# A change to a kernel

A Trainium2 kernel in Tile for eight cores. Each change is traced through the code before it is run; then its result is given, and at the end why.

## The inputs

From the reference program:

~~~python
kernel_name = 'mk_macaron_d1_jaxref_r8_b7d470'
_drawn_inputs = setup_float32
def setup_float32(seed: int=0):
    np.random.seed(seed)
    _w = jnp.asarray
    def _L0_attn_setup():
        import jax, jax.numpy as jnp
        import numpy as np
        B, T, C = (4, 512, 128)
        H = 16
        D = C // H
        W_SCALE = 0.02
        key = jax.random.key(0)
        ks = jax.random.split(key, 9)
        inp = {'x': jax.random.normal(ks[0], (B, T, C), dtype=jnp.float32)}
        for i, nm in enumerate(['q', 'k', 'v', 'o']):
            inp[f'W{nm}'] = jax.random.normal(ks[1 + i], (C, C), dtype=jnp.float32) * W_SCALE
            inp[f'b{nm}'] = jnp.zeros((C,), dtype=jnp.float32)
        return inp
    _L0_attn_in = _L0_attn_setup()
    def _L0_ffn_setup():
        import jax, jax.numpy as jnp
        import numpy as np
        E = 8
        K = 2
        CAP_FACTOR = 1.0
        key = jax.random.key(0)
        k0, k1, k2, k3 = jax.random.split(key, 4)
        B, S, M, H = (4, 256, 128, 512)
        x = jax.random.normal(k0, (B, S, M), jnp.float32)
        wg = jax.random.normal(k1, (M, E), jnp.float32) * 0.02
        w1 = jax.random.normal(k2, (E, M, H), jnp.float32) * 0.02
        b1 = jnp.zeros((E, H), jnp.float32)
        w2 = jax.random.normal(k3, (E, H, M), jnp.float32) * 0.02
        b2 = jnp.zeros((E, M), jnp.float32)
        return {'x': x, 'wg': wg, 'w1': w1, 'b1': b1, 'w2': w2, 'b2': b2}
    _L0_ffn_in = _L0_ffn_setup()
    _d = {'L0_attn_x': _L0_attn_in['x'], 'L0_attn_Wq': _L0_attn_in['Wq'], 'L0_attn_bq': _L0_attn_in['bq'], 'L0_attn_Wk': _L0_attn_in['Wk'], 'L0_attn_bk': _L0_attn_in['bk'], 'L0_attn_Wv': _L0_attn_in['Wv'], 'L0_attn_bv': _L0_attn_in['bv'], 'L0_attn_Wo': _L0_attn_in['Wo'], 'L0_attn_bo': _L0_attn_in['bo'], 'L0_ffn_wg': _L0_ffn_in['wg'], 'L0_ffn_w1': _L0_ffn_in['w1'], 'L0_ffn_b1': _L0_ffn_in['b1'], 'L0_ffn_w2': _L0_ffn_in['w2'], 'L0_ffn_b2': _L0_ffn_in['b2']}
    _x0 = _d['L0_attn_x']
    _d['L0_attn_x'] = jax.random.normal(jax.random.fold_in(jax.random.key(0), 1), (8, 512, 128), dtype=_x0.dtype)
    del _x0
    return _d
def setup_float32(seed=0):
    import zlib
    import numpy as np
    out = dict(_drawn_inputs(seed))
    spreads = {'L0_attn_bq': (0.0, 2.0),
     'L0_attn_bk': (0.0, 2.0),
     'L0_attn_bv': (0.0, 0.369),
     'L0_attn_bo': (0.0, 0.1),
     'L0_ffn_b1': (0.0, 0.381),
     'L0_ffn_b2': (0.0, 0.1)}
    factors = {'L0_attn_Wq': 37.826, 'L0_attn_Wk': 23.844, 'L0_attn_Wv': 8.0}
    for name, (base, spread) in spreads.items():
        noise = np.random.default_rng([zlib.crc32(name.encode()), seed]).standard_normal(out[name].shape)
        drawn = base * np.exp(spread * noise) if base else spread * noise
        out[name] = jnp.asarray(drawn.astype(out[name].dtype))
    for name, factor in factors.items():
        out[name] = (out[name] * factor).astype(out[name].dtype)
    return out
def setup_inputs():
    return {k: jnp.asarray(v).astype(jnp.bfloat16) for k, v in setup_float32(0).items()}
~~~

## The kernel

This version passes the check below.

~~~python
import ml_dtypes
import numpy as np
import concourse.bass as bass
from concourse import mybir
from concourse.kernels.custom_comms.mesh import tile_mesh_allgather_device
BF = mybir.dt.bfloat16
F32 = mybir.dt.float32
ALU = mybir.AluOpType
ACTF = mybir.ActivationFunctionType
AX = mybir.AxisListType
GROUPS = [list(range(8))]
CAP = 1024.0
def input_shard_spec():
    return {"L0_attn_x": (("core_a", "core_b", "hbm"), None, None)}
def bc(ap, axis, n):
    a = ap.unsqueeze(axis)
    shape = list(a.shape)
    shape[axis] = n
    return a.to_broadcast(shape)
def kernel(tc, ins, outs):
    nc = tc.nc
    x, out = ins["L0_attn_x"], outs[0]
    p = np.arange(128)
    ident = np.eye(128)
    lstr = (p[:, None] < p[None, :]).astype(np.float64)
    blk16 = ((p[:, None] // 8) == np.arange(16)[None, :]).astype(np.float64)
    bmask = ((p[:, None] // 8) == (p[None, :] // 8)).astype(np.float64)
    fold = np.eye(128)
    fold[127, :] = -1.0
    fold[:, 127] = 0.0
    ctab = nc.inline_tensor(
        np.concatenate([ident, fold, lstr, bmask, blk16], 1).astype(ml_dtypes.bfloat16), name="ctab"
    )
    lt = np.zeros((8, 8, 128), np.float32)
    for me in range(8):
        lt[me, :me, :] = 1.0
    ltab = nc.inline_tensor(lt.astype(ml_dtypes.bfloat16), name="ltab")
    with (
        tc.sbuf_pool(name="const", bufs=1) as cp,
        tc.sbuf_pool(name="work", bufs=1) as wp,
        tc.sbuf_pool(name="hp", bufs=5) as hp,
        tc.sbuf_pool(name="prp", bufs=4) as prp,
        tc.psum_pool(name="pu", bufs=4) as pu,
        tc.psum_pool(name="py", bufs=2) as py,
        tc.psum_pool(name="pm", bufs=2) as pm,
    ):
        x_bf = cp.tile([128, 4, 128], BF, name="x_bf")
        xr = x[:, :, :].rearrange("b (p j) c -> p (b j) c", p=128)
        ct = cp.tile([128, 528], BF, name="ct")
        wg = cp.tile([128, 8], BF, name="wg")
        w1r = cp.tile([128, 8, 512], BF, name="w1r")
        w1 = cp.tile([128, 8, 512], BF, name="w1")
        w2 = cp.tile([128, 8, 4, 128], BF, name="w2")
        wraw = cp.tile([128, 4, 128], BF, name="wraw")
        w1v = ins["L0_ffn_w1"][:, :, :].rearrange("e c h -> c e h")
        w2v = ins["L0_ffn_w2"][:, :, :].rearrange("e (p k) c -> p e k c", k=4)
        nc.sync.dma_start(out=x_bf[:, 0:2, :], in_=xr[:, 0:2, :])
        nc.scalar.dma_start(out=x_bf[:, 2:4, :], in_=xr[:, 2:4, :])
        nc.sync.dma_start(out=ct[:], in_=ctab[:, :])
        nc.scalar.dma_start(out=wg[:], in_=ins["L0_ffn_wg"][:, :])
        nc.scalar.preload_act_table_set("natural_log_exp_and_others")
        for e in (slice(0, 1), slice(1, 2), slice(2, 4), slice(4, 6), slice(6, 8)):
            nc.sync.dma_start(out=w1r[:, e, :], in_=w1v[:, e, :])
        idn, fld, lst, bm, b16 = ct[:, 0:128], ct[:, 128:256], ct[:, 256:384], ct[:, 384:512], ct[:, 512:528]
        pid = nc.gpsimd.partition_id()
        lme = cp.tile([8, 128], BF, name="lme")
        nc.gpsimd.dma_start(out=lme[:], in_=ltab[bass.ds(pid, 1), :, :].rearrange("o r p -> (o r) p"))
        b2s = cp.tile([8, 128], BF, name="b2s")
        nc.sync.dma_start(out=w1[127:128, :, :], in_=ins["L0_ffn_b1"][:, :].unsqueeze(0))
        nc.sync.dma_start(out=b2s[:], in_=ins["L0_ffn_b2"][:, :])
        nc.sync.dma_start(out=w2[:, 0:2, :, :], in_=w2v[:, 0:2, :, :])
        bkv = cp.tile([2, 256], BF, name="bkv")
        nc.gpsimd.memset(bkv[:, 0:128], 1.0)
        nc.gpsimd.memset(bkv[:, 128:256], 0.0)
        bq2 = cp.tile([2, 128], BF, name="bq2")
        nc.gpsimd.memset(bq2[:], 1.0)
        bo = cp.tile([1, 128], BF, name="bo")
        hold = cp.tile([1, 32], BF, name="hold")
        def late_loads(cnt):
            nc.sync.dma_start(out=hold[:], in_=cnt)
            nc.sync.dma_start(out=w2[:, 2:4, :, :], in_=w2v[:, 2:4, :, :])
            nc.sync.dma_start(out=w2[:, 4:8, :, :], in_=w2v[:, 4:8, :, :])
            for i, n in enumerate("qkvo"):
                nc.sync.dma_start(out=wraw[:, i, :], in_=ins["L0_attn_W" + n][:, :])
            nc.sync.dma_start(out=bkv[0:1, 0:128], in_=ins["L0_attn_bk"][:].unsqueeze(0))
            nc.sync.dma_start(out=bkv[0:1, 128:256], in_=ins["L0_attn_bv"][:].unsqueeze(0))
            nc.sync.dma_start(out=bq2[0:1, :], in_=ins["L0_attn_bq"][:].unsqueeze(0))
            nc.sync.dma_start(out=bo[:], in_=ins["L0_attn_bo"][:].unsqueeze(0))
        junk = cp.tile([128, 512], BF, name="junk")
        nc.vector.memset(junk[:], 1.0)
        one2 = cp.tile([2, 512], BF, name="one2")
        nc.vector.memset(one2[:], 1.0)
        onec = cp.tile([128, 1], BF, name="onec")
        nc.vector.memset(onec[:], 1.0)
        one8 = cp.tile([8, 128], BF, name="one8")
        nc.vector.memset(one8[:], 1.0)
        epsr = cp.tile([1, 8], BF, name="epsr")
        for e in range(8):
            nc.vector.memset(epsr[:, e : e + 1], -1e-7 * e)
        e127 = cp.tile([1, 128], BF, name="e127")
        nc.vector.memset(e127[:], 0.0)
        nc.vector.memset(e127[:, 127:128], 1.0)
        epst = cp.tile([128, 1], F32, name="epst")
        nc.vector.memset(epst[:], 1e-5)
        neg1 = cp.tile([128, 1], F32, name="neg1")
        nc.vector.memset(neg1[:], -1.0)
        H0, H1 = slice(0, 2), slice(2, 4)
        xnf = []
        for i in range(2):
            t = wp.tile([128, 4, 128], BF, name="xnf%d" % i)
            nc.gpsimd.memset(t[:, :, 127:128], 1.0)
            xnf.append(t)
        class Norm:
            def __init__(self, xin, xn, tg, ncol):
                self.xin, self.xn, self.tg, self.ncol = xin, xn, tg, ncol
                self.st = wp.tile([128, 4, 6], F32, name="st" + tg)
                self.mv = wp.tile([128, 4, 2], F32, name="mv" + tg)
                self.lg = wp.tile([128, 4], F32, name="lg" + tg)
                self.rs = wp.tile([128, 4], F32, name="rs" + tg)
                self.xt = wp.tile([128, 4, 128], BF, name="xt" + tg)
            def stats(self, js):
                for j in range(js.start, js.stop):
                    nc.vector.bn_stats(self.st[:, j, :], self.xin[:, j, :])
                for j in range(js.start, js.stop):
                    nc.vector.bn_aggr(self.mv[:, j, :], self.st[:, j, :])
                nc.scalar.activation(self.lg[:, js], self.mv[:, js, 1], ACTF.Ln, bias=epst[:])
                nc.scalar.activation(self.rs[:, js], self.lg[:, js], ACTF.Exp, scale=-0.5)
            def normalise(self, js, pool=False):
                for j in range(js.start, js.stop):
                    eng = nc.gpsimd if pool and j == js.stop - 1 else nc.vector
                    eng.tensor_scalar(
                        self.xn[:, j, 0 : self.ncol], self.xin[:, j, 0 : self.ncol],
                        self.mv[:, j, 0:1], self.rs[:, j : j + 1], ALU.subtract, ALU.mult,
                    )
            def transpose(self, js, on_act=False):
                n = js.stop - js.start
                tp = pm.tile([128, n, 128], BF, name="tp", tag="m")
                for j in range(js.start, js.stop):
                    nc.tensor.transpose(tp[:, j - js.start, :], self.xn[:, j, :], idn)
                if on_act:
                    nc.scalar.activation(self.xt[:, js, :], tp[:], ACTF.Copy)
                else:
                    nc.vector.tensor_copy(self.xt[:, js, :], tp[:])
            def apply(self, js, on_act=False):
                self.normalise(js)
                self.transpose(js, on_act)
        class Ffn:
            def __init__(self, xin, nrm, tg, res, dve_relu):
                self.xin, self.xt, self.tg, self.res = xin, nrm.xt, tg, res
                self.w1k = w1[:].rearrange("c e (p k) -> c e k p", k=4)
                self.hs = {}
                self.first = []
                self.dve_relu = dve_relu
                self.ys = {}
                self.mx = wp.tile([128, 4, 8], F32, name="mx" + tg)
                self.acc = wp.tile([128, 4, 128], F32, name="acc" + tg)
                self.lps = None
            def logits(self, js):
                if self.lps is None:
                    self.lps = pm.tile([128, 4, 8], F32, name="lps" + self.tg, tag="m")
                for j in range(js.start, js.stop):
                    nc.tensor.matmul(self.lps[:, j, :], lhsT=self.xt[:, j, :], rhs=wgf[:, 0:8], start=True, stop=False)
                    nc.tensor.matmul(self.lps[:, j, :], lhsT=self.xt[:, j, :], rhs=wgf[:, 8:16], start=False, stop=True)
                for j in range(js.start, js.stop):
                    nc.vector.max(self.mx[:, j, :], self.lps[:, j, :])
            def counts(self):
                tg, mx = self.tg, self.mx
                M = wp.tile([128, 4, 2, 8], BF, name="M" + tg)
                self.M = M
                nc.vector.tensor_tensor(M[:], bc(self.lps[:], 2, 2), bc(mx[:, :, 0:2], 3, 8), ALU.is_equal)
                Mf = M[:].rearrange("p j k e -> p j (k e)")
                self.Mf = Mf
                cps = pm.tile([1, 2, 16], F32, name="cps", tag="m")
                for i in range(2):
                    nc.tensor.matmul(cps[:], lhsT=onec[:], rhs=Mf[:, 2 * i : 2 * i + 2, :], start=(i == 0), stop=(i == 1))
                cnt = wp.tile([1, 32], BF, name="cnt" + tg)
                nc.vector.tensor_copy(cnt[:], cps[:].rearrange("p i f -> p (i f)"))
                every = wp.tile([8, 32], BF, name="every" + tg)
                self.every, self.cnt = every, cnt
                with tc.collective(replica_groups=GROUPS, shared_outs=[every[:]], sems=1) as cc:
                    (recv,) = cc.sems
                    inc = cc.remote_dma_broadcast_einops(
                        every[:], cnt[:], remote_sem=recv, repeat="R p f -> S (R p) f"
                    )
                    cc.wait_inc(recv, inc, acquire=[every[:]])
            def ratio(self):
                tg, mx = self.tg, self.mx
                self.d = wp.tile([128, 4], F32, name="d" + tg)
                self.ex = wp.tile([128, 4], F32, name="ex" + tg)
                nc.vector.tensor_tensor(self.d[:], mx[:, :, 1], mx[:, :, 0], ALU.subtract)
                nc.scalar.activation(self.ex[:], self.d[:], ACTF.Exp)
            def weights(self):
                tg, d, ex = self.tg, self.d, self.ex
                g = wp.tile([128, 4, 2], F32, name="g" + tg)
                nc.vector.tensor_scalar(d[:], ex[:], 1.0, 2.0, ALU.add, ALU.mult)
                nc.vector.reciprocal(g[:, :, 0], d[:])
                nc.vector.tensor_tensor(g[:, :, 1], g[:, :, 0], ex[:], ALU.mult)
                self.MG = wp.tile([128, 4, 2, 8], F32, name="MG" + tg)
                nc.vector.tensor_tensor(self.MG[:], self.M[:], bc(g[:], 3, 8), ALU.mult)
            def positions(self):
                Mf = self.Mf
                self.pos = pm.tile([128, 4, 16], F32, name="pos", tag="m")
                for j in range(4):
                    nc.tensor.matmul(self.pos[:], lhsT=lst, rhs=bc(Mf[:, j, :], 1, 4), start=(j == 0), stop=False)
                for j in range(3):
                    nc.tensor.matmul(self.pos[:, j + 1 : 4, :], lhsT=idn, rhs=bc(Mf[:, j, :], 1, 3 - j), start=False, stop=False)
            def gates(self):
                tg, every, pos = self.tg, self.every, self.pos
                for i in range(2):
                    nc.tensor.matmul(pos[:], lhsT=lme[:], rhs=bc(every[:, 16 * i : 16 * i + 16], 1, 4), start=False, stop=False)
                    nc.tensor.matmul(
                        pos[:, :, 8:16], lhsT=one8[:], rhs=bc(every[:, 16 * i : 16 * i + 8], 1, 4), start=False, stop=(i == 1)
                    )
                V = wp.tile([128, 4, 16], F32, name="V" + tg)
                nc.vector.scalar_tensor_tensor(
                    V[:], pos[:], CAP, self.MG[:].rearrange("p j k e -> p j (k e)"), ALU.is_lt, ALU.mult
                )
                self.G = wp.tile([128, 4, 8], F32, name="G" + tg)
                nc.vector.tensor_tensor(self.G[:], V[:, :, 0:8], V[:, :, 8:16], ALU.add)
                self.Gb = wp.tile([128, 4, 8], BF, name="Gb" + tg)
                nc.vector.tensor_tensor(self.Gb[:], V[:, :, 0:8], V[:, :, 8:16], ALU.add)
            def bias2a(self):
                gtp = pm.tile([8, 4, 128], F32, name="gtp", tag="m")
                for j in range(4):
                    nc.tensor.matmul(gtp[:, j, :], lhsT=self.Gb[:, j, :], rhs=idn, start=True, stop=True)
                self.gt = wp.tile([8, 4, 128], BF, name="gt" + self.tg)
                nc.scalar.activation(self.gt[:], gtp[:], ACTF.Copy)
            def bias2b(self):
                bps = pm.tile([128, 4, 128], F32, name="bps", tag="m")
                for j in range(4):
                    nc.tensor.matmul(bps[:, j, :], lhsT=self.gt[:, j, :], rhs=b2s[:], start=True, stop=True)
                nc.vector.tensor_tensor(self.acc[:], bps[:], self.xin[:], ALU.add)
            def up(self, u):
                hf, e = u // 8, u % 8
                h = hp.tile([128, 4, 256], BF, name="h", tag="h")
                self.hs[u] = h
                rhs = self.xt[:, 2 * hf : 2 * hf + 2, :].rearrange("c j t -> c (j t)")
                for a in range(2):
                    ps = pu.tile([128, 2, 256], F32, name="ups", tag="u")
                    for k in range(2):
                        nc.tensor.matmul(ps[:, k, :], lhsT=self.w1k[:, e, 2 * a + k, :], rhs=rhs, start=True, stop=True)
                    if a == 1 and u in self.dve_relu:
                        nc.vector.tensor_scalar(h[:, 2:4, :], ps[:], 0.0, None, ALU.max)
                    else:
                        nc.scalar.activation(h[:, 2 * a : 2 * a + 2, :], ps[:], ACTF.Relu)
            def down(self, u):
                hf, e = u // 8, u % 8
                y = py.tile([128, 2, 128], F32, name="y", tag="y")
                self.ys[u] = y
                for j in range(2):
                    for k in range(4):
                        nc.tensor.matmul(
                            y[:, j, :], lhsT=self.hs[u][:, k, 128 * j : 128 * j + 128], rhs=w2[:, e, k, :],
                            start=(k == 0), stop=(k == 3),
                        )
            def combine(self, u):
                hf, e = u // 8, u % 8
                js = slice(2 * hf, 2 * hf + 2)
                y = self.ys[u]
                if e >= (6 if hf == 0 else 5):
                    for i in range(2):
                        j = 2 * hf + i
                        nc.vector.scalar_tensor_tensor(
                            (self.res if e == 7 else self.acc)[:, j, :], y[:, i, :], self.G[:, j, e : e + 1],
                            self.acc[:, j, :], ALU.mult, ALU.add,
                        )
                else:
                    pr = prp.tile([128, 2, 128], F32, name="pr", tag="pr")
                    nc.vector.tensor_tensor(pr[:], y[:], bc(self.G[:, js, e], 2, 128), ALU.mult)
                    if u <= 1:
                        self.first.append(pr)
                    else:
                        self.gather(js, pr)
            def gather(self, js, pr):
                nc.gpsimd.tensor_tensor(self.acc[:, js, :], self.acc[:, js, :], pr[:], ALU.add)
            def run(self, hook):
                for u in range(16):
                    if u != 0:
                        self.up(u)
                    hook(u, 0)
                    if u == 0:
                        self.weights()
                        self.positions()
                    if u == 1:
                        self.gates()
                    if u >= 2:
                        self.down(u - 2)
                        if u == 4:
                            self.bias2b()
                            for pr in self.first:
                                self.gather(H0, pr)
                        self.combine(u - 2)
                    if u == 2:
                        self.bias2a()
                    hook(u, 1)
                for u in (14, 15):
                    if u == 15:
                        hook(u, 2)
                    self.down(u)
                    self.combine(u)
        ENG = {mybir.EngineType.SP, mybir.EngineType.PE, mybir.EngineType.Activation, mybir.EngineType.DVE}
        with tc.manual_schedule(engines=ENG):
            def keep_warm(n):
                warm = py.tile([128, 512], F32, name="warm", tag="y")
                for i in range(n):
                    nc.tensor.matmul(warm[:], lhsT=junk[:, 0:128], rhs=junk[:], start=True, stop=True)
            def tick_over(n):
                warm = py.tile([128, 512], F32, name="warm", tag="y")
                for i in range(n):
                    nc.tensor.matmul(warm[:, 0:128], lhsT=junk[:, 0:128], rhs=junk[:, 0:128], start=True, stop=True)
            keep_warm(6)
            n1 = Norm(x_bf, xnf[0], "1", 127)
            n1.stats(H0)
            n1.stats(H1)
            wgp = pm.tile([128, 8], F32, name="wgp", tag="m")
            nc.tensor.matmul(wgp[:], lhsT=e127[:], rhs=epsr[:], start=True, stop=False)
            nc.tensor.matmul(wgp[:], lhsT=fld, rhs=wg[:], start=False, stop=True)
            tick_over(4)
            wgf = cp.tile([128, 16], BF, name="wgf")
            x1 = wp.tile([128, 4, 128], F32, name="x1")
            f1 = Ffn(x_bf, n1, "1", x1, (8, 10, 12, 14, 15))
            def fold_w1(e, on_act):
                wps = pm.tile([128, 512], F32, name="wps", tag="m")
                nc.tensor.matmul(wps[:], lhsT=fld, rhs=w1r[:, e, :], start=True, stop=True)
                if on_act:
                    nc.scalar.activation(w1[0:127, e, :], wps[0:127, :], ACTF.Copy)
                else:
                    nc.vector.tensor_copy(w1[0:127, e, :], wps[0:127, :])
            n1.normalise(H0)
            n1.normalise(H1)
            nc.vector.tensor_copy(wgf[:, 0:8], wgp[:])
            nc.vector.tensor_tensor(wgf[:, 8:16], wgp[:], wgf[:, 0:8], ALU.subtract)
            n1.transpose(H0, True)
            tick_over(3)
            fold_w1(0, True)
            n1.transpose(H1)
            tick_over(4)
            f1.logits(H0)
            fold_w1(1, True)
            f1.logits(H1)
            f1.ratio()
            f1.up(0)
            f1.counts()
            late_loads(f1.cnt[:])
            tick_over(6)
            def fold_rest(u):
                if u <= 5:
                    fold_w1(u + 2, False)
            xn2 = wp.tile([128, 4, 128], BF, name="xn2")
            n2 = Norm(x1, xn2, "2", 128)
            xt2 = n2.xt
            fq = wp.tile([128, 512], BF, name="fq")
            eq = wp.tile([128, 512], F32, name="eq")
            rq = wp.tile([128, 512], F32, name="rq")
            fk = wp.tile([128, 4, 128], BF, name="fk")
            ek = wp.tile([128, 4, 128], F32, name="ek")
            rk = wp.tile([128, 4, 128], F32, name="rk")
            vv = wp.tile([128, 4, 144], BF, name="vv")
            nc.gpsimd.memset(vv[:, :, 128:144], 1.0)
            wt = cp.tile([128, 4, 128], BF, name="wt")
            def prep_attn():
                wps = pm.tile([128, 4, 128], BF, name="wtp", tag="m")
                for i in range(4):
                    nc.tensor.transpose(wps[:, i, :], wraw[:, i, :], idn)
                nc.scalar.activation(wt[:], wps[:], ACTF.Copy)
            kq = {}
            def project(js, pools):
                kp, vp, qp = (p.tile([128, 2, 128], F32, name="kvq", tag=t) for p, t in pools)
                for j in range(js.start, js.stop):
                    i = j - js.start
                    nc.tensor.matmul(kp[:, i, :], lhsT=one2[:, 0:128], rhs=bkv[:, 0:128], start=(i == 0), stop=False)
                    nc.tensor.matmul(vp[:, i, :], lhsT=one2[:, 0:128], rhs=bkv[:, 128:256], start=(i == 0), stop=False)
                nc.tensor.matmul(qp[:], lhsT=bq2[:], rhs=one2[:, 0:256], start=True, stop=False)
                kq[js.start] = kp, vp, qp[:].rearrange("c j t -> c (j t)")
            def project2(js):
                kp, vp, qp = kq[js.start]
                for w, y in ((1, kp), (2, vp)):
                    for j in range(js.start, js.stop):
                        i = j - js.start
                        nc.tensor.matmul(y[:, i, :], lhsT=xt2[:, j, :], rhs=wt[:, w, :], start=False, stop=(i == 1))
                nc.tensor.matmul(qp, lhsT=wt[:, 0, :], rhs=xt2[:, js, :].rearrange("c j t -> c (j t)"), start=False, stop=True)
            def phi_k1(js):
                kp, vp, qp = kq[js.start]
                nc.vector.tensor_scalar(rk[:, js, :], kp[:], 1.0, None, ALU.min)
                nc.scalar.activation(ek[:, js, :], rk[:, js, :], ACTF.Exp, bias=neg1[:])
            def phi_k2(js):
                nc.vector.tensor_tensor(fk[:, js, :], ek[:, js, :], kq[js.start][0][:], ALU.max)
            def copy_v(js):
                nc.scalar.activation(vv[:, js, 0:128], kq[js.start][1][:], ACTF.Copy)
            def phi_q1(js):
                qp = kq[js.start][2]
                ts = slice(128 * js.start, 128 * js.stop)
                nc.scalar.activation(rq[:, ts], qp, ACTF.Relu, bias=1.0, scale=-1.0)
                nc.scalar.activation(eq[:, ts], rq[:, ts], ACTF.Exp, scale=-1.0)
            def phi_q2(js):
                ts = slice(128 * js.start, 128 * js.stop)
                nc.vector.tensor_tensor(fq[:, ts], eq[:, ts], kq[js.start][2], ALU.max)
            spun = {}
            def spin(n):
                if "t" not in spun:
                    spun["t"] = pm.tile([128, 512], F32, name="spun", tag="m")
                for i in range(n):
                    nc.tensor.matmul(spun["t"][:, 0:128], lhsT=junk[:, 0:128], rhs=junk[:, 0:128], start=True, stop=True)
            def hook1(u, ph):
                if ph == 0:
                    fold_rest(u)
                    return
                if u == 6:
                    prep_attn()
                if u == 9:
                    n2.stats(H0)
                if u == 10:
                    n2.normalise(H0)
                if u == 11:
                    n2.transpose(H0)
                if ph == 2:
                    project(H0, ((pu, "u"), (pu, "u"), (pu, "u")))
                    project2(H0)
                    phi_k1(H0)
                    copy_v(H0)
                    phi_q1(H0)
            f1.run(hook1)
            n2.stats(H1)
            phi_k2(H0)
            project(H1, ((py, "y"), (py, "y"), (pu, "u")))
            spin(10)
            n2.normalise(H1, True)
            phi_q2(H0)
            spin(10)
            n2.transpose(H1, True)
            spin(5)
            project2(H1)
            phi_k1(H1)
            copy_v(H1)
            phi_k2(H1)
            phi_q1(H1)
            spin(12)
            kv = pu.tile([128, 144], F32, name="kv", tag="u")
            for j in range(4):
                nc.tensor.matmul(kv[:], lhsT=fk[:, j, :], rhs=vv[:, j, :], start=(j == 0), stop=(j == 3))
            kvm = wp.tile([128, 144], BF, name="kvm")
            nc.vector.tensor_tensor(kvm[:], kv[:], ct[:, 384:528], ALU.mult)
            phi_q2(H1)
            spin(4)
            o = wp.tile([128, 4, 128], BF, name="o")
            den = wp.tile([128, 4, 16], F32, name="den")
            rden = wp.tile([128, 4, 16], F32, name="rden")
            ot = wp.tile([128, 4, 128], BF, name="ot")
            x2 = wp.tile([128, 4, 128], F32, name="x2")
            n3 = Norm(x2, xnf[1], "3", 127)
            x3 = wp.tile([128, 4, 128], BF, name="x3")
            f2 = Ffn(x2, n3, "3", x3, (3, 5, 7, 9, 11, 13, 15))
            nps, aps, otp = {}, {}, {}
            def numden(js):
                nps[js.start] = pu.tile([128, 2, 144], F32, name="nps", tag="u")
                for i in range(2):
                    j = js.start + i
                    nc.tensor.matmul(
                        nps[js.start][:, i, :], lhsT=fq[:, 128 * j : 128 * j + 128], rhs=kvm[:],
                        start=True, stop=True,
                    )
            def divide(js):
                np_ = nps[js.start]
                nc.vector.tensor_scalar(den[:, js, :], np_[:, :, 128:144], 1e-6, None, ALU.max)
                nc.vector.reciprocal(rden[:, js, :], den[:, js, :])
                nc.vector.tensor_tensor(
                    o[:, js, :].rearrange("p j (h e) -> p j h e", h=16),
                    np_[:, :, 0:128].rearrange("p j (h e) -> p j h e", h=16),
                    bc(rden[:, js, :], 3, 8),
                    ALU.mult,
                )
            def out_bias(js):
                aps[js.start] = py.tile([128, 2, 128], F32, name="aps", tag="y")
                for i in range(2):
                    nc.tensor.matmul(
                        aps[js.start][:, i, :], lhsT=one2[0:1, 0:128], rhs=bo[:], start=(i == 0), stop=False
                    )
            def turn(js):
                otp = pm.tile([128, 2, 128], BF, name="otp", tag="m")
                for i in range(2):
                    nc.tensor.transpose(otp[:, i, :], o[:, js.start + i, :], idn)
                nc.scalar.activation(ot[:, js, :], otp[:], ACTF.Copy)
            def out_proj(js):
                for i in range(2):
                    nc.tensor.matmul(
                        aps[js.start][:, i, :], lhsT=ot[:, js.start + i, :], rhs=wt[:, 3, :], start=False, stop=(i == 1)
                    )
                nc.vector.tensor_tensor(x2[:, js, :], aps[js.start][:], x1[:, js, :], ALU.add)
            numden(H0)
            numden(H1)
            out_bias(H0)
            out_bias(H1)
            divide(H0)
            spin(8)
            turn(H0)
            divide(H1)
            spin(5)
            out_proj(H0)
            turn(H1)
            n3.stats(H0)
            spin(5)
            out_proj(H1)
            n3.normalise(H0, True)
            spin(12)
            n3.transpose(H0, True)
            n3.stats(H1)
            spin(6)
            f2.logits(H0)
            f2.up(0)
            n3.normalise(H1, True)
            n3.transpose(H1)
            f2.logits(H1)
            f2.ratio()
            f2.counts()
            spun.clear()
            ov = out[:, :, :].rearrange("r (p j) c -> p r j c", p=128)
            def send(js):
                got = cp.tile([128, 8, 256], BF, name="got%d" % js.start)
                tile_mesh_allgather_device(
                    tc, got[:], x3[:, js, :].rearrange("p j c -> p (j c)"), "R p f -> S p R f", replica_groups=GROUPS
                )
                nc.sync.dma_start(out=ov[:, :, js, :], in_=got[:].rearrange("p r (j c) -> p r j c", j=2))
            def hook2(u, ph):
                if ph == 1 and u == 10:
                    send(H0)
            f2.run(hook2)
            send(H1)
~~~

## The check

Each version is built for the chip and then run in the instruction-level simulator with its race detector on. The run must end, and the outputs must be finite and agree with the reference within bounds. A version can fail by a data race, a semaphore race, a deadlock, NaN or inf, wrong values, a read of memory that it has not written, or a refusal by the build. The simulator fills memory that was never written with NaN and refuses most reads of bytes that still belong to an earlier tile. Tile gives a tile its slot at its first write; tiles of one tag take their slots in the order in which the code first writes them, while other ready work may be reordered; a deadlock over slots is found when the kernel is built.

## Change 1, to the kernel above

~~~diff
--- before.py
+++ after.py
@@ -38,7 +38,7 @@
     with (
         tc.sbuf_pool(name="const", bufs=1) as cp,
         tc.sbuf_pool(name="work", bufs=1) as wp,
-        tc.sbuf_pool(name="hp", bufs=5) as hp,
+        tc.sbuf_pool(name="hp", bufs=6) as hp,
         tc.sbuf_pool(name="prp", bufs=4) as prp,
         tc.psum_pool(name="pu", bufs=4) as pu,
         tc.psum_pool(name="py", bufs=2) as py,
@@ -105,6 +105,8 @@
         neg1 = cp.tile([128, 1], F32, name="neg1")
         nc.vector.memset(neg1[:], -1.0)
         H0, H1 = slice(0, 2), slice(2, 4)
+        G3, Q2, Q3 = slice(0, 3), slice(2, 3), slice(3, 4)
+        UNITS = [(js, e) for js in (H0, Q2, Q3) for e in range(8)]
         xnf = []
         for i in range(2):
             t = wp.tile([128, 4, 128], BF, name="xnf%d" % i)
@@ -118,18 +120,18 @@
                 self.lg = wp.tile([128, 4], F32, name="lg" + tg)
                 self.rs = wp.tile([128, 4], F32, name="rs" + tg)
                 self.xt = wp.tile([128, 4, 128], BF, name="xt" + tg)
-            def stats(self, js):
+            def stats(self, js, src=None):
                 for j in range(js.start, js.stop):
-                    nc.vector.bn_stats(self.st[:, j, :], self.xin[:, j, :])
+                    nc.vector.bn_stats(self.st[:, j, :], self.xin[:, j, :] if src is None else src[:, j - js.start, :])
                 for j in range(js.start, js.stop):
                     nc.vector.bn_aggr(self.mv[:, j, :], self.st[:, j, :])
                 nc.scalar.activation(self.lg[:, js], self.mv[:, js, 1], ACTF.Ln, bias=epst[:])
                 nc.scalar.activation(self.rs[:, js], self.lg[:, js], ACTF.Exp, scale=-0.5)
-            def normalise(self, js, pool=False):
+            def normalise(self, js, src=None):
                 for j in range(js.start, js.stop):
-                    eng = nc.gpsimd if pool and j == js.stop - 1 else nc.vector
-                    eng.tensor_scalar(
-                        self.xn[:, j, 0 : self.ncol], self.xin[:, j, 0 : self.ncol],
+                    x_j = self.xin[:, j, 0 : self.ncol] if src is None else src[:, j - js.start, 0 : self.ncol]
+                    nc.vector.tensor_scalar(
+                        self.xn[:, j, 0 : self.ncol], x_j,
                         self.mv[:, j, 0:1], self.rs[:, j : j + 1], ALU.subtract, ALU.mult,
                     )
             def transpose(self, js, on_act=False):
@@ -231,41 +233,44 @@
                     nc.tensor.matmul(bps[:, j, :], lhsT=self.gt[:, j, :], rhs=b2s[:], start=True, stop=True)
                 nc.vector.tensor_tensor(self.acc[:], bps[:], self.xin[:], ALU.add)
             def up(self, u):
-                hf, e = u // 8, u % 8
-                h = hp.tile([128, 4, 256], BF, name="h", tag="h")
+                js, e = UNITS[u]
+                n = js.stop - js.start
+                h = hp.tile([128, 4, 128 * n], BF, name="h", tag="h")
                 self.hs[u] = h
-                rhs = self.xt[:, 2 * hf : 2 * hf + 2, :].rearrange("c j t -> c (j t)")
-                for a in range(2):
-                    ps = pu.tile([128, 2, 256], F32, name="ups", tag="u")
-                    for k in range(2):
-                        nc.tensor.matmul(ps[:, k, :], lhsT=self.w1k[:, e, 2 * a + k, :], rhs=rhs, start=True, stop=True)
-                    if a == 1 and u in self.dve_relu:
-                        nc.vector.tensor_scalar(h[:, 2:4, :], ps[:], 0.0, None, ALU.max)
+                rhs = self.xt[:, js, :].rearrange("c j t -> c (j t)")
+                kk = 4 // n
+                for a in range(n):
+                    ps = pu.tile([128, kk, 128 * n], F32, name="ups", tag="u")
+                    for k in range(kk):
+                        nc.tensor.matmul(ps[:, k, :], lhsT=self.w1k[:, e, kk * a + k, :], rhs=rhs, start=True, stop=True)
+                    if a == n - 1 and u in self.dve_relu:
+                        nc.vector.tensor_scalar(h[:, kk * a : kk * a + kk, :], ps[:], 0.0, None, ALU.max)
                     else:
-                        nc.scalar.activation(h[:, 2 * a : 2 * a + 2, :], ps[:], ACTF.Relu)
+                        nc.scalar.activation(h[:, kk * a : kk * a + kk, :], ps[:], ACTF.Relu)
             def down(self, u):
-                hf, e = u // 8, u % 8
-                y = py.tile([128, 2, 128], F32, name="y", tag="y")
+                js, e = UNITS[u]
+                n = js.stop - js.start
+                y = py.tile([128, n, 128], F32, name="y", tag="y")
                 self.ys[u] = y
-                for j in range(2):
+                for j in range(n):
                     for k in range(4):
                         nc.tensor.matmul(
                             y[:, j, :], lhsT=self.hs[u][:, k, 128 * j : 128 * j + 128], rhs=w2[:, e, k, :],
                             start=(k == 0), stop=(k == 3),
                         )
             def combine(self, u):
-                hf, e = u // 8, u % 8
-                js = slice(2 * hf, 2 * hf + 2)
+                js, e = UNITS[u]
+                n = js.stop - js.start
                 y = self.ys[u]
-                if e >= (6 if hf == 0 else 5):
-                    for i in range(2):
-                        j = 2 * hf + i
+                if e >= 6:
+                    for i in range(n):
+                        j = js.start + i
                         nc.vector.scalar_tensor_tensor(
                             (self.res if e == 7 else self.acc)[:, j, :], y[:, i, :], self.G[:, j, e : e + 1],
                             self.acc[:, j, :], ALU.mult, ALU.add,
                         )
                 else:
-                    pr = prp.tile([128, 2, 128], F32, name="pr", tag="pr")
+                    pr = prp.tile([128, n, 128], F32, name="pr", tag="pr")
                     nc.vector.tensor_tensor(pr[:], y[:], bc(self.G[:, js, e], 2, 128), ALU.mult)
                     if u <= 1:
                         self.first.append(pr)
@@ -273,31 +278,32 @@
                         self.gather(js, pr)
             def gather(self, js, pr):
                 nc.gpsimd.tensor_tensor(self.acc[:, js, :], self.acc[:, js, :], pr[:], ALU.add)
-            def run(self, hook):
-                for u in range(16):
-                    if u != 0:
-                        self.up(u)
-                    hook(u, 0)
-                    if u == 0:
-                        self.weights()
-                        self.positions()
-                    if u == 1:
-                        self.gates()
-                    if u >= 2:
-                        self.down(u - 2)
-                        if u == 4:
+            def run(self, n0, hook):
+                self.weights()
+                self.positions()
+                done = 0
+                def lower(upto):
+                    nonlocal done
+                    while done < 24 and done <= upto:
+                        self.down(done)
+                        if done == 2:
                             self.bias2b()
                             for pr in self.first:
                                 self.gather(H0, pr)
-                        self.combine(u - 2)
-                    if u == 2:
-                        self.bias2a()
-                    hook(u, 1)
-                for u in (14, 15):
-                    if u == 15:
-                        hook(u, 2)
-                    self.down(u)
-                    self.combine(u)
+                        self.combine(done)
+                        hook("down", done)
+                        if done == 0:
+                            self.bias2a()
+                        done += 1
+                for u in range(n0, 24):
+                    self.up(u)
+                    hook("up", u)
+                    if u == n0:
+                        self.gates()
+                    else:
+                        lower(min(u - 2, done) if u < 10 else u - 3)
+                hook("last", 23)
+                lower(23)
         ENG = {mybir.EngineType.SP, mybir.EngineType.PE, mybir.EngineType.Activation, mybir.EngineType.DVE}
         with tc.manual_schedule(engines=ENG):
             def keep_warm(n):
@@ -318,7 +324,7 @@
             tick_over(4)
             wgf = cp.tile([128, 16], BF, name="wgf")
             x1 = wp.tile([128, 4, 128], F32, name="x1")
-            f1 = Ffn(x_bf, n1, "1", x1, (8, 10, 12, 14, 15))
+            f1 = Ffn(x_bf, n1, "1", x1, (10, 13, 16, 19, 22))
             def fold_w1(e, on_act):
                 wps = pm.tile([128, 512], F32, name="wps", tag="m")
                 nc.tensor.matmul(wps[:], lhsT=fld, rhs=w1r[:, e, :], start=True, stop=True)
@@ -365,19 +371,20 @@
                 nc.scalar.activation(wt[:], wps[:], ACTF.Copy)
             kq = {}
             def project(js, pools):
-                kp, vp, qp = (p.tile([128, 2, 128], F32, name="kvq", tag=t) for p, t in pools)
-                for j in range(js.start, js.stop):
-                    i = j - js.start
+                n = js.stop - js.start
+                kp, vp, qp = (p.tile([128, n, 128], F32, name="kvq", tag=t) for p, t in pools)
+                for i in range(n):
                     nc.tensor.matmul(kp[:, i, :], lhsT=one2[:, 0:128], rhs=bkv[:, 0:128], start=(i == 0), stop=False)
                     nc.tensor.matmul(vp[:, i, :], lhsT=one2[:, 0:128], rhs=bkv[:, 128:256], start=(i == 0), stop=False)
-                nc.tensor.matmul(qp[:], lhsT=bq2[:], rhs=one2[:, 0:256], start=True, stop=False)
+                nc.tensor.matmul(qp[:], lhsT=bq2[:], rhs=one2[:, 0 : 128 * n], start=True, stop=False)
                 kq[js.start] = kp, vp, qp[:].rearrange("c j t -> c (j t)")
             def project2(js):
                 kp, vp, qp = kq[js.start]
                 for w, y in ((1, kp), (2, vp)):
                     for j in range(js.start, js.stop):
-                        i = j - js.start
-                        nc.tensor.matmul(y[:, i, :], lhsT=xt2[:, j, :], rhs=wt[:, w, :], start=False, stop=(i == 1))
+                        nc.tensor.matmul(
+                            y[:, j - js.start, :], lhsT=xt2[:, j, :], rhs=wt[:, w, :], start=False, stop=(j == js.stop - 1)
+                        )
                 nc.tensor.matmul(qp, lhsT=wt[:, 0, :], rhs=xt2[:, js, :].rearrange("c j t -> c (j t)"), start=False, stop=True)
             def phi_k1(js):
                 kp, vp, qp = kq[js.start]
@@ -391,6 +398,8 @@
                 qp = kq[js.start][2]
                 ts = slice(128 * js.start, 128 * js.stop)
                 nc.scalar.activation(rq[:, ts], qp, ACTF.Relu, bias=1.0, scale=-1.0)
+            def phi_qe(js):
+                ts = slice(128 * js.start, 128 * js.stop)
                 nc.scalar.activation(eq[:, ts], rq[:, ts], ACTF.Exp, scale=-1.0)
             def phi_q2(js):
                 ts = slice(128 * js.start, 128 * js.stop)
@@ -401,46 +410,62 @@
                     spun["t"] = pm.tile([128, 512], F32, name="spun", tag="m")
                 for i in range(n):
                     nc.tensor.matmul(spun["t"][:, 0:128], lhsT=junk[:, 0:128], rhs=junk[:, 0:128], start=True, stop=True)
-            def hook1(u, ph):
-                if ph == 0:
-                    fold_rest(u)
-                    return
-                if u == 6:
-                    prep_attn()
-                if u == 9:
-                    n2.stats(H0)
-                if u == 10:
-                    n2.normalise(H0)
-                if u == 11:
-                    n2.transpose(H0)
-                if ph == 2:
-                    project(H0, ((pu, "u"), (pu, "u"), (pu, "u")))
-                    project2(H0)
-                    phi_k1(H0)
-                    copy_v(H0)
-                    phi_q1(H0)
-            f1.run(hook1)
-            n2.stats(H1)
-            phi_k2(H0)
-            project(H1, ((py, "y"), (py, "y"), (pu, "u")))
-            spin(10)
-            n2.normalise(H1, True)
-            phi_q2(H0)
-            spin(10)
-            n2.transpose(H1, True)
-            spin(5)
-            project2(H1)
-            phi_k1(H1)
-            copy_v(H1)
-            phi_k2(H1)
-            phi_q1(H1)
+            x1h = wp.tile([128, 4, 128], BF, name="x1h")
+            x1l = wp.tile([128, 4, 128], BF, name="x1l")
+            def split(js):
+                nc.gpsimd.tensor_copy(x1h[:, js, :], x1[:, js, :])
+                nc.gpsimd.tensor_tensor(x1l[:, js, :], x1[:, js, :], x1h[:, js, :], ALU.subtract)
+            def hook1(what, u):
+                if what == "up":
+                    if u <= 5:
+                        fold_w1(u + 2, False)
+                    if u == 8:
+                        prep_attn()
+                    if u == 11:
+                        n2.normalise(H0)
+                    if u == 13:
+                        n2.transpose(H0)
+                    if u == 20:
+                        n2.normalise(Q2)
+                    if u == 22:
+                        n2.transpose(Q2)
+                elif what == "down":
+                    if u == 7:
+                        n2.stats(H0)
+                    if u == 15:
+                        n2.stats(Q2)
+                    if u == 22:
+                        phi_k1(G3)
+                        copy_v(G3)
+                        phi_q1(G3)
+                        split(G3)
+                else:
+                    project(G3, ((pu, "u"), (pu, "u"), (pu, "u")))
+                    project2(G3)
+            f1.run(1, hook1)
+            n2.stats(Q3)
+            phi_k2(G3)
+            phi_qe(G3)
+            project(Q3, ((py, "y"), (py, "y"), (pu, "u")))
             spin(12)
+            n2.normalise(Q3)
+            phi_q2(G3)
+            n2.transpose(Q3, True)
+            split(Q3)
+            spin(3)
+            project2(Q3)
+            phi_k1(Q3)
+            copy_v(Q3)
+            phi_k2(Q3)
+            phi_q1(Q3)
+            phi_qe(Q3)
+            spin(6)
             kv = pu.tile([128, 144], F32, name="kv", tag="u")
             for j in range(4):
                 nc.tensor.matmul(kv[:], lhsT=fk[:, j, :], rhs=vv[:, j, :], start=(j == 0), stop=(j == 3))
             kvm = wp.tile([128, 144], BF, name="kvm")
             nc.vector.tensor_tensor(kvm[:], kv[:], ct[:, 384:528], ALU.mult)
-            phi_q2(H1)
+            phi_q2(Q3)
             spin(4)
             o = wp.tile([128, 4, 128], BF, name="o")
             den = wp.tile([128, 4, 16], F32, name="den")
@@ -449,7 +474,7 @@
             x2 = wp.tile([128, 4, 128], F32, name="x2")
             n3 = Norm(x2, xnf[1], "3", 127)
             x3 = wp.tile([128, 4, 128], BF, name="x3")
-            f2 = Ffn(x2, n3, "3", x3, (3, 5, 7, 9, 11, 13, 15))
+            f2 = Ffn(x2, n3, "3", x3, (4, 6, 9, 12, 15, 18, 21))
             nps, aps, otp = {}, {}, {}
             def numden(js):
                 nps[js.start] = pu.tile([128, 2, 144], F32, name="nps", tag="u")
@@ -471,10 +496,11 @@
                 )
             def out_bias(js):
                 aps[js.start] = py.tile([128, 2, 128], F32, name="aps", tag="y")
+                y = aps[js.start][:]
+                nc.tensor.matmul(y, lhsT=idn, rhs=x1h[:, js, :], start=True, stop=False)
+                nc.tensor.matmul(y, lhsT=idn, rhs=x1l[:, js, :], start=False, stop=False)
                 for i in range(2):
-                    nc.tensor.matmul(
-                        aps[js.start][:, i, :], lhsT=one2[0:1, 0:128], rhs=bo[:], start=(i == 0), stop=False
-                    )
+                    nc.tensor.matmul(y[:, i, :], lhsT=one2[0:1, 0:128], rhs=bo[:], start=False, stop=False)
             def turn(js):
                 otp = pm.tile([128, 2, 128], BF, name="otp", tag="m")
                 for i in range(2):
@@ -485,43 +511,51 @@
                     nc.tensor.matmul(
                         aps[js.start][:, i, :], lhsT=ot[:, js.start + i, :], rhs=wt[:, 3, :], start=False, stop=(i == 1)
                     )
-                nc.vector.tensor_tensor(x2[:, js, :], aps[js.start][:], x1[:, js, :], ALU.add)
+            def norm3(js):
+                n3.normalise(js, aps[js.start])
+                nc.scalar.activation(x2[:, js, :], aps[js.start][:], ACTF.Copy)
             numden(H0)
             numden(H1)
             out_bias(H0)
             out_bias(H1)
             divide(H0)
-            spin(8)
+            spin(4)
             turn(H0)
             divide(H1)
-            spin(5)
+            spin(4)
             out_proj(H0)
+            n3.stats(H0, aps[0])
+            spin(2)
             turn(H1)
-            n3.stats(H0)
             spin(5)
             out_proj(H1)
-            n3.normalise(H0, True)
-            spin(12)
+            norm3(H0)
+            n3.stats(H1, aps[2])
+            spin(5)
             n3.transpose(H0, True)
-            n3.stats(H1)
-            spin(6)
+            norm3(H1)
+            spin(4)
             f2.logits(H0)
             f2.up(0)
-            n3.normalise(H1, True)
+            f2.up(1)
             n3.transpose(H1)
             f2.logits(H1)
             f2.ratio()
+            f2.up(2)
             f2.counts()
             spun.clear()
             ov = out[:, :, :].rearrange("r (p j) c -> p r j c", p=128)
             def send(js):
-                got = cp.tile([128, 8, 256], BF, name="got%d" % js.start)
+                n = js.stop - js.start
+                got = cp.tile([128, 8, 128 * n], BF, name="got%d" % js.start)
                 tile_mesh_allgather_device(
                     tc, got[:], x3[:, js, :].rearrange("p j c -> p (j c)"), "R p f -> S p R f", replica_groups=GROUPS
                 )
-                nc.sync.dma_start(out=ov[:, :, js, :], in_=got[:].rearrange("p r (j c) -> p r j c", j=2))
-            def hook2(u, ph):
-                if ph == 1 and u == 10:
+                nc.sync.dma_start(out=ov[:, :, js, :], in_=got[:].rearrange("p r (j c) -> p r j c", j=n))
+            def hook2(what, u):
+                if what == "down" and u == 7:
                     send(H0)
-            f2.run(hook2)
-            send(H1)
+                if what == "down" and u == 15:
+                    send(Q2)
+            f2.run(3, hook2)
+            send(Q3)
~~~

### Trace

1. The diff, in order.
- Pool `hp` goes from 5 to 6 slots of [128,4,256] bf16.
- `G3`, `Q2`, `Q3` and `UNITS` are added: 24 units, H0 e0-7, then column 2 e0-7, then column 3 e0-7.
- `Norm.stats` and `Norm.normalise` gain `src`; the Pool variant goes.
- `up`, `down` and `combine` take js and n from `UNITS` (tags `h`, `u`, `y`, `pr`).
- `run(n0, hook)` replaces the 16-trip loop; hooks become ("up", u), ("down", u) and ("last", 23).
- The `dve_relu` tuples change.
- `project` and `project2` take n columns; `phi_qe` is split off.
- `x1h`, `x1l` and `split` are added on Pool; `hook1` is rewritten, and `fold_rest` is no longer its first line.
- `out_bias` adds x1 through the PE; `norm3` reads `aps` in PSUM; ACT writes `x2`.
- `f2.up(1)` and `f2.up(2)` move ahead of `run(3, hook2)`; `send` runs three times.

2. `hp` slots. In f2, units 0, 1 and 2 are up before run(3). At u=3 `gates` runs and no down does; at u=4, after up(4), five h tiles live and `lower(min(2, 0))` does down 0. At u=9 done is 5, so h 5..9 live: five. At u=10 up gives 6..10, then `lower(7)` does 6 and 7. Later the lag is three: at up(23) h 20..23 live. Six slots are enough, and the two added KiB are no concern.

3. Shapes in `up`. For n=2, kk=2 and two PSUM tiles are [128,2,256] F32, 2048 bytes. For n=1, kk=4 and a=0 only: [128,4,128], also 2048 bytes, and k=0..3 covers all of h. With u in `dve_relu`, a == n-1 == 0 sends the whole relu to DVE. Each fits one bank. The widths agree in `down`, where lhsT is `hs[u][:, k, 0:128]`.

4. Can `first` or `acc` be used early? In `lower`, combine(0) and combine(1) store pr in `first`; at done == 2 `bias2b()` writes acc, then two gathers run, then combine(2). `bias2a` ran after done == 0 and wrote `gt`. Four `pr` slots hold these. `gates`, which writes G, comes at u == n0, before the first lower. Settled by the order of those lines.

5. The hooks' trips are where the moved block must be counted. Old code: `for u in range(16)` calls `hook(u, 0)` from u=0, and `fold_rest(u)` does `fold_w1(u + 2, False)` for u=0..5, so e=2,3,4,5,6,7. Ahead of the run stand `fold_w1(0, True)` and `fold_w1(1, True)`. New code: `for u in range(n0, 24): self.up(u); hook("up", u)` with `f1.run(1, hook1)`. Trip u=1 folds e=3; u=2 folds e=4; u=5 folds e=7. Trip u=0 does not exist.

6. Does another line fold expert 2? The text between the two `fold_w1` calls and `hook1` is unchanged: it calls `f1.up(0)`, `f1.counts()`, `late_loads` and `tick_over(6)`, and defines `fold_rest` without calling it. No `fold_w1(2, ...)` remains.

7. Who else writes `w1[0:127, 2, :]`? The DMA `out=w1[127:128, :, :]` writes partition 127 only. The `w1v` loads go to `w1r`, not `w1`. So partitions 0..126 of expert 2, 512 columns, are never written.

8. Who reads them? `f1.up(2)` has js=H0, e=2: `lhsT=self.w1k[:, e, kk * a + k, :]` takes all 128 partitions of `w1`. The same happens in f1 units 10 and 18 and in f2 units 2, 10 and 18. A semaphore cannot help, because no writer exists to be waited on. The bytes are the simulator's NaN fill, so the matmul's stationary operand is unwritten on every schedule.

9. Would a build fault come earlier? Tag `u`, 4 slots: `project(G3)` takes three tiles [128,3,128], 1536 bytes each, after up(23); Q3's qp takes the fourth. kv follows phi_k2(G3), copy_v and phi_q2(G3), whose reads free slots, and two nps find the others. Tag `y`, 2 slots: Q3's kp and vp end at phi_k2(Q3) and copy_v(Q3), before `out_bias` takes both. Tag `m`: pos plus one wps is two; lps plus tp is two, with `spun`'s last use, spin(4), before f2's lps. No cycle shows.

10. Remaining places. The ("down", 22) hook runs inside `lower(23)`, after ("last", 23) has set `kq[0]`; done is 21 there, since u=23 ran `lower(20)`. x1 column 2 is complete at combine(15), in trip u=18, before normalise at up 20 and transpose at up 22. `split` runs on Pool with SBUF operands only, legal under the Trainium skill's PSUM page, which bars GpSimd from PSUM. In `out_bias` the first matmul covers all 256 columns with start=True and the rest are start=False, so, as that page states for `first_mm`, nothing clears bits mid-group. `norm3` reads PSUM on DVE and ACT, both allowed, with Tile ordering the bank. `got0`, `got2` and `got3` are distinct tiles.

11. Weighing. Slots, shapes and accumulation flags close. One fault is certain on every schedule: the loop now starts at u=1, the fold of expert 2 is lost, and `f1.up(2)` reads 127 partitions of `w1` that nothing wrote. The forecast is a failure by reading unwritten memory; NaN in the hidden tile is the nearest other label.

Verdict before the run: it reads memory that it has not written, or goes out of bounds (chance of passing: 3 in 100).

### Result

The version read memory that it had not written, or went out of bounds.

~~~text
concourse.bass_interp.WorkerFailure: Worker process crashed during simulation: 1 (exit code 1), 2 (exit code 1), 3 (exit code 1), 4 (exit code 1), 5 (exit code 1), 7 (exit code 1), 8 (exit code 1)
Worker 1 raised RuntimeError: Attempt to read data for sbuf tensor w1_119 (id: 10) accessed memory that's partially uninitialized
(The other workers' errors are in this exception's `raised`, and on stderr.)
~~~

## Trying a fix

Steps 5 to 8 found it: `w1_119` is tile `w1`, partly uninitialized because the `u=0` trip that folded expert 2 is gone. A repair must write `w1[0:127, 2, :]` before `up(2)`; ahead of `f1.run` it keeps the old order of the `m` tiles.

~~~diff
--- before.py
+++ after.py
@@ -443,4 +443,5 @@
                     project(G3, ((pu, "u"), (pu, "u"), (pu, "u")))
                     project2(G3)
+            fold_w1(2, False)
             f1.run(1, hook1)
             n2.stats(Q3)
~~~

The added fold writes partitions 0 to 126 of expert 2; the bias load already covers 127, and the hooks fold experts 3 to 7. Its one new `m` tile comes after `cps` and before `pos`, as in the passing kernel, and DVE frees it at once. What remains is a fault in the new attention or PSUM residual path that the early crash hid; the counts of slots and flags speak against one. Chance of passing: 88 in 100.

The patched version passed the check.

The pass confirms that the missing fold was the fault and that no second fault of the change stops the check; the patched version was not run on a chip. The patch cures: expert 2 gets its writer, at the place in the order that the old trip had. It gives up no part of the change. `hook1` at ("up", 1), which runs before `up(2)`, is another place for the fold.

## Why change 1 failed

The rule is that every byte that a plain matmul reads needs a writer; it comes from the message and the check, and the missing writer comes from the code. Before the change, trip `u=0` called `fold_rest(0)`, which supplied it.

A chip would be harmed: the code gives the matmul whatever bytes SBUF held as expert 2's weights, so wrong sums would follow (not run).

The trace in hindsight. The forecast was right, by the true cause. Steps 5 to 8 decided it.

Step 2 holds. The line is `lower(min(u - 2, done) if u < 10 else u - 3)`; in f2 the first down is at u=4 and each trip up to u=9 does one, so at up(9) done is 5 and h 5..9 live. After that trip done is 6, at up(10) h 6..10 live, and `lower(7)` does 6 and 7.

Step 6 is false where it calls the text between the two `fold_w1` calls and `hook1` unchanged: the diff alters `project` and `project2`, splits `phi_qe` off `phi_q1` and adds `split` there. None of those lines calls `fold_w1`, so the step's conclusion stands.

Step 10's "done is 21 there" holds on entry to `lower(23)`; at the ("down", 22) hook done is 22, because `done += 1` comes after the hook. `kq[0]` is set before either point.

Step 9's slot argument was partial, but the results agree with its "No cycle shows": the failing version reached simulation, and the patched version, with one more `m` tile, passed.

To carry over. When a loop's first trip is moved out by hand, list everything its hook did on that trip and find a line that still does each piece, before trusting the new start index.
